# A change to a kernel

A Trainium2 kernel in raw Bass. Each change is traced through the code before it is run; then its result is given, and at the end why.

## The inputs

From the reference program:

~~~python
kernel_name = 'mk_decoder_postln_d1_seqx_r8_4dee4f'
~~~

The reference program's inputs, by name, type and shape:

~~~text
x: float32 [16, 56, 128]
ctx_768: float32 [16, 1500, 96]
L0_attn_in_proj_w: float32 [128, 288]
L0_attn_conv_w: float32 [4, 1, 288]
L0_attn_conv_b: float32 [288]
L0_attn_theta: float32 [1, 1, 32, 4, 4]
L0_attn_decay_slopes: float32 [28]
L0_attn_anchor_slopes: float32 [4]
L0_attn_score_scale: float32 [32]
L0_attn_deriv_logits: float32 [3]
L0_attn_norm_scale: float32 [32]
L0_attn_W_re: float32 [16, 4]
L0_attn_W_im: float32 [16, 4]
L0_attn_out_proj_w: float32 [128, 128]
L0_xattn_Wq: float32 [128, 128]
L0_xattn_bq: float32 [128]
L0_xattn_Wk: float32 [96, 128]
L0_xattn_bk: float32 [128]
L0_xattn_Wv: float32 [96, 128]
L0_xattn_bv: float32 [128]
L0_ffn_Wr: float32 [8, 128]
L0_ffn_br: float32 [8]
L0_ffn_W1: float32 [8, 512, 128]
L0_ffn_b1: float32 [8, 512]
L0_ffn_W2: float32 [8, 128, 512]
L0_ffn_b2: float32 [8, 128]
L0_ffn_gamma: float32 [128]
L0_ffn_beta: float32 [128]
~~~

## The kernel

This version passes the check below. Parts that the changes do not touch are left out, as marked.

~~~python
from contextlib import ExitStack
from math import log, pi, sqrt
import numpy as np
import concourse.bass as bass
from concourse import mybir
ALU = mybir.AluOpType
ACT = mybir.ActivationFunctionType
AX = mybir.AxisListType
F32 = mybir.dt.float32
F16 = mybir.dt.float16
U32 = mybir.dt.uint32
B, L, D = 16, 56, 128
K, H, M = 32, 4, 4
TAPS = 4
SK, DC = 1500, 96
E, F = 8, 512
T = B * L
HALVES = 2
HB = B // HALVES
HW = HB * L
PAIRS = B // 2
PT = 2 * L
PPH = PAIRS // HALVES
GAP = 64
GT = GAP + L
KP, KC = 125, 12
KR = 128
SN = 500
SB = SK // SN
# ... lines 30 to 32 left out
MAGIC = 1.5 * 2.0 ** 23
TURN = 6.283185
# ... lines 35 to 41 stand in the diff
    at, n = {}, 0
    for name, width in names:
        at[name] = (n, n + width)
        n += width
    return at, n
class Own:
    def __init__(self, eng, sem):
        self.eng, self.sem, self.base, self.n = eng, sem, 0, 0
    def turn(self, base):
        self.base, self.n = base, 0
    def mark(self, ins):
        ins.then_inc(self.sem, 1)
        self.n += 1
        return self.base + self.n
    def need(self, value):
        self.eng.wait_ge(self.sem, value)
def decoder_kernel(nc, x_T, x_tok, ctx, ctx_T, first, conv_w, small, w_1, w_2, out):
    with ExitStack() as stack:
        def sb(name, shape, dt=F32):
            return stack.enter_context(nc.sbuf_tensor(name, shape, dt))
        def sem(name):
            return stack.enter_context(nc.semaphore(name))
        bank = stack.enter_context(nc.psum_tensor("bank", [128, 8, 512], F32))
# ... lines 65 to 69 left out
        def par(name, rows=128):
            a, b = at1[name] if name in at1 else at2[name]
            return (first_sb if name in at1 else small_sb)[0:rows, a:b]
        ident = par("ident")
        w_conv = sb("w_conv", [128, 3, TAPS, D])
        w_blk = sb("w_blk", [128, 2 * M, D])
        w_rin = sb("w_rin", [128, 2 * M, H])
        time_w = sb("time_w", [128, L])
        reset = sb("reset", [128, M * HW])
        cst = sb("cst", [128, 4])
        sp = sb("sp", [128, 4])
# ... lines 81 to 91 stand in the diff
        turned_late = sb("turned_late", [128, 2 * T])
        x2T = turned_late[:, 0:T]
# ... lines 94 to 99 stand in the diff
        ph_0 = sb("ph_0", [128, M, HW])
        pc_0 = sb("pc_0", [128, M, HW])
        ph = [ph_0[:], turned_late[:, 0:M * HW].rearrange("p (m w) -> p m w", m=M)]
        pc = [pc_0[:], rows_late[:, 0:M * HW].rearrange("p (m w) -> p m w", m=M)]
        work = max((2 * M + 1) * HW, FC * PAIRS * HT)
        terms = sb("terms", [128, work])
        sums = sb("sums", [128, work])
        squares = sb("squares", [128, 2 * M * HW])
        y_gated = sb("y_gated", [128, HALVES, HW])
# ... lines 109 to 116 stand in the diff
        den = sb("den", [GT, 2])
        rden = sb("rden", [GT, 2])
        res = sb("res", [PT, D])
        x2_now = sb("x2_now", [PT, D])
        stat = sb("stat", [PT, PAIRS, 6])
# ... lines 122 to 128 stand in the diff
        w1l = sb("w1l", [128, 2, F], F16)
        w2h = sb("w2h", [128, 2, FC, D], F16)
        w2l = sb("w2l", [128, 2, FC, D], F16)
# ... lines 132 to 151 left out
        s_par = sem("small_params_loaded")
        s_xtok = sem("x_tokens_loaded")
        s_ctx = [sem(f"ctx_loaded_{s}") for s in range(2)]
        s_ctxT = [sem(f"ctxT_loaded_{s}") for s in range(2)]
# ... lines 156 to 160 left out
        s_xv = sem("values_read")
        s_sc = sem("scores_read")
        s_warm = sem("ones_for_warming")
# ... lines 164 to 166 left out
        s_sd = sem("small_dve")
        s_gate = sem("gate_read")
        s_phase = sem("phase_reduced")
# ... lines 170 to 173 left out
        s_re = sem("re_sums_done")
        s_ims = sem("im_sums_done")
        s_sq = sem("squares_done")
        s_blk = sem("group_weights_ready")
        s_y = sem("y_done")
        s_ss = sem("square_sums_done")
        s_v = sem("variance_ready")
        s_f = sem("factor_ready")
        s_yg = sem("y_gated_ready")
        s_o = sem("mix_out_done")
        s_var = sem("mix_variance_ready")
        s_rstd = sem("mix_rstd_ready")
        s_x1 = sem("x1_ready")
        s_x1t = sem("x1_turned")
# ... lines 188 to 195 stand in the diff
        a_res, a_rstd, a_x2 = sem("attended_stats_ready"), sem("attend_rstd_ready"), sem("x2_ready")
        a_x2t, a_x2T, a_x2s = sem("x2_turned"), sem("x2T_ready"), sem("x2_split")
# ... lines 198 to 212 left out
        s_store = sem("stored")
        block = stack.enter_context(nc.Block())
# ... lines 215 to 226 stand in the diff
            sp_.dma_start(first_sb[:], first).then_inc(s_in, 16)
            def taps(g):
                sp_.dma_start(convw_sb[:, g].rearrange("p k n -> p (k n)"),
                              conv_w[g * TAPS * D:(g + 1) * TAPS * D].partition_broadcast(128)).then_inc(s_cw[g], 16)
# ... lines 231 to 273 left out
            for half in range(HALVES):
# ... lines 275 to 278 left out
                sp_.dma_start(out[:, w, :], x1[:, w, :]).then_inc(s_store, 16)
            sp_.wait_ge(s_store, 16 * HALVES)
        @block.tensor
        def _(pe):
            def keep_warm(n, to=O_BANK[0]):
                for _ in range(n):
                    mm = pe.matmul(bank[:, to, 0:HW // 2], reset[:, 0:D], reset[:, 0:HW // 2], start=True,
# ... lines 286 to 292 stand in the diff
                pe.wait_ge(s_convw, (VALUE, SCORE, GATE).index(g) + 1)
                for k in range(TAPS):
                    mm = pe.matmul(bank[:, Z[c, g], 0:HW], w_conv[:, g, k, :],
                                   xpad[:, HB * c:HB * (c + 1), k:k + L], start=(k == 0), stop=(k == TAPS - 1))
# ... lines 297 to 304 stand in the diff
                    mm = pe.matmul(bank[:, Y_BANK[c], 0:HW], w_blk[:, j, :], sums[:, j * HW:(j + 1) * HW],
                                   start=(j == 0), stop=(j == 2 * M - 1))
                mm.then_inc(s_y, 1)
            def group_squares(c, first, last):
                for j in range(first, last):
# ... lines 310 to 316 stand in the diff
            def project_out(c):
                pe.wait_ge(s_yg, c + 1)
                for j in range(PPH):
# ... lines 320 to 428 stand in the diff
                    mm = pe.matmul(bank[:, n % 4, 0:HW], w[:, s, f * 128:(f + 1) * 128],
                                   x[:, c * HW:(c + 1) * HW], start=(k == 0), stop=(k == 2))
                mm.then_inc(m_l1, 1)
            def outs(e, s, n, last=False):
# ... lines 433 to 449 left out
                if last:
                    mm.then_inc(m_last, 1)
                elif n % 2:
                    mm.then_inc(m_l2, 1)
            def logits(i):
                return pe.matmul(bank[0:PT, 4, i * E:(i + 1) * E], x2T[:, i * PT:(i + 1) * PT], par("w_r"),
                                 start=True, stop=True)
            pe.wait_ge(m_wl, 1)
# ... lines 458 to 481 stand in the diff
                hidden(0, 0, n)
            pe.wait_ge(m_rw, 1)
            for i in range(PAIRS):
                mm = pe.transpose(bank[0:E, 4 + i // PPH, (i % PPH) * PT:(i % PPH + 1) * PT], rw[:, i, :],
                                  ident[0:PT, 0:PT])
            mm.then_inc(m_rt, 1)
            keep_warm(3, 7)
            for i in range(PAIRS):
                if i % PPH == 0:
                    pe.wait_ge(m_rwT, i // PPH + 1)
# ... lines 492 to 521 left out
        def _(act):
# ... lines 523 to 533 left out
            def read_values(c):
                act.wait_ge(s_z, Z[c, VALUE] + 1)
                nc.scalar.activation(xv[:, c, :], bank[:, Z[c, VALUE], 0:HW], ACT.Identity,
                                     bias=par("conv_b")[:, 0:1]).then_inc(s_xv, 1)
# ... lines 538 to 545 left out
            def read_gates(c):
                act.wait_ge(s_z, Z[c, GATE] + 1)
                gr = own.mark(nc.scalar.activation(xg[:, c, :], bank[:, Z[c, GATE], 0:HW], ACT.Identity,
                                                   bias=par("conv_b")[:, 1:2]))
                own.need(gr)
                nc.scalar.activation(gate[:, c, :], xg[:, c, :], ACT.Tanh, scale=0.5).then_inc(s_gate, 1)
            def angles(c):
                act.wait_ge(s_xv, c + 1)
                for k in range(2):
                    for m in (2 * k, 2 * k + 1):
                        ins = nc.scalar.activation(ph[c][:, m, :], xv[:, c, :], ACT.Identity, scale=theta_t[:, m:m + 1])
                    ins.then_inc(s_angle, 1)
            def cosines(c):
                for k in range(2):
                    m = slice(2 * k, 2 * k + 2)
                    act.wait_ge(s_phase, 2 * c + k + 1)
                    a = own.mark(nc.scalar.activation(pc[c][:, m, :], ph[c][:, m, :], ACT.Abs))
                    own.need(a)
                    nc.scalar.activation(pc[c][:, m, :], pc[c][:, m, :], ACT.Sin, scale=-TURN,
                                         bias=cst[:, C_HALFPI:C_HALFPI + 1]).then_inc(s_cos, 1)
            def sines(c):
                for k in range(2):
                    m = slice(2 * k, 2 * k + 2)
# ... lines 569 to 578 stand in the diff
                own.need(a)
                nc.scalar.activation(sc[:, c, :], sc[:, c, :], ACT.Exp, scale=-0.5,
                                     bias=cst[:, C_FACTOR:C_FACTOR + 1]).then_inc(s_f, 1)
            def inv_std(own_, var, tmp, to, done):
# ... lines 583 to 664 stand in the diff
                    act.wait_ge(m_b1, e + 1)
                act.wait_ge(m_l1, 8 * e + n + 1)
# ... lines 667 to 669 left out
            def relu_again(e, s, n, wait=True):
# ... lines 671 to 673 left out
                nc.scalar.activation(hid[:, n % 4, :], bank[:, n % 4, 0:HW], ACT.Relu, scale=1.0 / WS,
                                     bias=b1_now[:, s, f:f + 1]).then_inc(m_relu, 1)
# ... lines 676 to 735 left out
        def _(dve):
# ... lines 737 to 759 left out
            V.tensor_scalar(sp[:, 3:4], sp[:, 3:4], -1.0, None, ALU.mult).then_inc(s_sd, 1)
            V.tensor_tensor(sbias[:], par("conv_b")[:, 2:3], par("score_scale"), ALU.mult).then_inc(s_sd, 1)
# ... lines 762 to 768 left out
            fold(SCORE)
            fold(GATE)
# ... lines 771 to 786 stand in the diff
                V.tensor_scalar(sc[:, c, :], sc[:, c, :], 20.0, -20.0, ALU.min, ALU.max).then_inc(s_score, 1)
            def gates(c):
                dve.wait_ge(s_gate, c + 1)
                own.mark(V.scalar_tensor_tensor(gate[:, c, :], gate[:, c, :], 1.0, xg[:, c, :], ALU.add, ALU.mult))
# ... lines 791 to 813 left out
            def cos_terms(c, k):
                dve.wait_ge(s_cos, 2 * c + k + 1)
                dve.wait_ge(s_poly, c + 1)
                return own.mark(V.tensor_tensor(terms[:, k * W2:(k + 1) * W2].rearrange("p (m w) -> p m w", m=2),
                                                pc[c][:, 2 * k:2 * k + 2, :],
                                                poly[c].unsqueeze(1).broadcast_to([128, 2, HW]), ALU.mult))
            def sin_terms(c, k):
                dve.wait_ge(s_sin, 2 * c + k + 1)
                at = W + k * W2
                return own.mark(V.tensor_tensor(terms[:, at:at + W2].rearrange("p (m w) -> p m w", m=2),
                                                ph[c][:, 2 * k:2 * k + 2, :],
                                                poly[c].unsqueeze(1).broadcast_to([128, 2, HW]), ALU.mult))
# ... lines 826 to 847 stand in the diff
                                             ALU.max, ALU.mult))
                own.need(a)
                return own.mark(V.tensor_tensor(sc[:, c, :], sc[:, c, :], sc[:, c, :], ALU.mult))
            def split(which, e, s, turn, own_):
                raw = w_raw[:, s, which, :]
                high, low = ((w1h[:, s, :], w1l[:, s, :]),
                             (w2h[:, s].rearrange("p f d -> p (f d)"), w2l[:, s].rearrange("p f d -> p (f d)")))[which]
                dve.wait_ge(s_w[2 * which + s], turn)
                a = own_.mark(V.tensor_scalar(high, raw, WS, None, ALU.mult))
                own_.need(a)
                V.scalar_tensor_tensor(low, raw, WS, high, ALU.mult, ALU.subtract).then_inc(m_wl, 1)
            def variance(c):
                dve.wait_ge(s_ss, c + 1)
                own.need(dens[c])
                V.scalar_tensor_tensor(sc[:, c, :], bank[:, SS_BANK[c], 0:HW], 1.0 / (2 * H * M), sc[:, c, :],
                                       ALU.mult, ALU.add).then_inc(s_v, 1)
            def gated(c):
# ... lines 865 to 986 stand in the diff
                w = slice(c * PPH, (c + 1) * PPH)
                V.tensor_tensor(hl[:, s, f, w, 0:PT], hid[:, n % 4, :].rearrange("p (j t) -> p j t", j=PPH),
                                hh[:, s, f, w, 0:PT], ALU.subtract).then_inc(m_hl, 1)
            def add_outs(e, s, half):
                dve.wait_ge(m_l2, 2 * e + half + 3)
                dve.wait_ge(m_acc, 2 * e + half + 3)
                for j in range(PPH):
                    i = half * PPH + j
                    ins = V.scalar_tensor_tensor(acc[:, i, :], bank[0:PT, 4 + 2 * s + half, j * D:(j + 1) * D],
                                                 rws[:, i, bass.ds(e, 1)], acc[:, i, :], ALU.mult, ALU.add)
                ins.then_inc(m_acc, 1)
# ... lines 998 to 1004 stand in the diff
            weight_own = Own(dve, mo_v)
# ... lines 1006 to 1012 left out
            V.tensor_tensor(tsm[:, 0, :], top[:, :, 1], top[:, :, 0], ALU.subtract).then_inc(m_e, 1)
# ... lines 1014 to 1166 left out
def kernel(x, ctx_768, L0_attn_in_proj_w, L0_attn_conv_w, L0_attn_conv_b, L0_attn_theta, L0_attn_decay_slopes,
# ... lines 1168 to 1173 left out
    def f32(a):
        return np.asarray(a)
# ... lines 1176 to 1186 left out
    w_ri = np.concatenate([f32(L0_attn_W_re).reshape(H, M, H), f32(L0_attn_W_im).reshape(H, M, H)], axis=1)
    ns = f32(L0_attn_norm_scale).reshape(2, H, M).transpose(1, 0, 2).reshape(H, 2 * M)
    small = {
# ... lines 1190 to 1196 left out
        "norm_scale": np.tile(ns, (K, 1)),
        "w_ri": np.tile(w_ri.reshape(H, 2 * M * H), (K, 1)),
# ... lines 1199 to 1205 stand in the diff
        "w_r": f32(L0_ffn_Wr).T,
        "b_r": rows(L0_ffn_br),
# ... lines 1208 to 1233 left out
~~~

## The check

Each version is built for the chip and then run in the instruction-level simulator with its race detector on. The run must end, and the outputs must be finite and agree with the reference within bounds. A version can fail by a data race, a semaphore race, a deadlock, NaN or inf, wrong values, a read of memory that it has not written, or a refusal by the build. The simulator fills memory that was never written with NaN and refuses most reads of bytes that still belong to an earlier tile. The race detector takes semaphore waits and drains, with what follows from them, as order. Queue order serves between TensorE's matmuls and transposes, except in the row-tile case below; on another engine it does not order a compute instruction's write after an earlier compute instruction's read, whatever the distance. It also counts as data races, when nothing orders them, two engines on one PSUM bank and 32-partition quadrant, reads included; two matmuls from different row tiles of one tiling mode into one bank and quadrant; and two Pool instructions in which different Q7 cores both read or both write the same 16 partitions, the cores being counted from each operand's start partition. A wait on an engine's compute instruction covers its earlier compute instructions. Most reads of SBUF or PSUM bytes last written under another tensor's name are refused, padding included.

## Change 1, to the kernel above

~~~diff
--- before.py
+++ after.py
@@ -35,7 +35,7 @@
 LN_EPS = 1e-5
 V_DOWN = 20
 FIRST = [("w_in", 3 * D), ("conv_b", 3), ("theta", M), ("slope", 1), ("dist", L), ("score_scale", 1), ("deriv", 3)]
-SMALL = [("norm_scale", 2 * M), ("w_ri", 2 * M * H), ("group_mask", D), ("ident", D), ("w_out", D), ("w_q", D),
+SMALL = [("norm_scale", 2 * M), ("w_ri", 2 * M * H), ("group_mask", D), ("ident", D), ("w_out", D), ("w_qT", D),
          ("b_q", 1), ("w_k", DC + 1), ("w_v", D), ("w_r", E), ("b_r", E), ("gamma", D), ("beta", D), ("b_1", E * FC),
          ("b_2", D), ("iota", E)]
 def places(names):
@@ -81,11 +81,10 @@
         dsm = sb("dsm", [128, 12])
         theta_t = sb("theta_t", [128, M])
         sbias = sb("sbias", [128, 1])
-        qbias = sb("qbias", [128, 1])
+        qkbias = sb("qkbias", [DC + 1, 1])
         xpad = sb("xpad", [128, B, L + TAPS - 1])
         xtok = sb("xtok", [PT, PAIRS, D])
         x1 = sb("x1", [PT, PAIRS, D])
-        x1T = sb("x1T", [128, T])
         rows_late = sb("rows_late", [128, 2 * PAIRS * D])
         x2 = rows_late[0:PT, 0:PAIRS * D].rearrange("p (i d) -> p i d", i=PAIRS)
         x2b = rows_late[0:PT, PAIRS * D:].rearrange("p (i d) -> p i d", i=PAIRS)
@@ -94,6 +93,7 @@
         x2h = turned_late[:, T:T + T // 2].bitcast(F16)
         x2l = turned_late[:, T + T // 2:].bitcast(F16)
         xv = sb("xv", [128, HALVES, HW])
+        x1T = xv[:].rearrange("p c w -> p (c w)")
         xg = sb("xg", [128, HALVES, HW])
         sc = sb("sc", [128, HALVES, HW])
         gate = sb("gate", [128, HALVES, HW])
@@ -109,8 +109,8 @@
         poly = [sb("poly_0", [128, HW])[:], y_gated[:, 1, :]]
         ctx_slot = sb("ctx_slot", [KR, 2, 2, KC, DC])
         ctxT_slot = sb("ctxT_slot", [DC + 1, 2, 2, SK])
-        q_sb = sb("q_sb", [128, PT])
-        qk_sb = sb("qk_sb", [DC + 1, PT])
+        w_qk = sb("w_qk", [128, DC + 1])
+        qk_all = sb("qk_all", [DC + 1, T + GAP - L])
         neg_max = sb("neg_max", [128, 1])
         u_sb = sb("u_sb", [GT, DC + 1])
         uT_sb = sb("uT_sb", [DC + 1, PT])
@@ -122,7 +122,12 @@
         mv = sb("mv", [PT, PAIRS, 2])
         lnv = sb("lnv", [PT, PAIRS])
         rstd = sb("rstd", [PT, PAIRS])
+        attend_rstd = sb("attend_rstd", [PT, 1])
+        attend_lnv = sb("attend_lnv", [PT, 1])
+        attend_mv = sb("attend_mv", [PT, 2])
+        attend_stat = sb("attend_stat", [PT, 6])
         exp_sb = [squares[0:GT, s * SK:(s + 1) * SK] for s in range(2)]
+        squares_at = [squares[:], terms[:, 0:2 * M * HW]]
         expT_sb = ph_0[0:KP].rearrange("p m w -> p (m w)")[:, 0:KC * GT].rearrange("p (c q) -> p c q", c=KC)
         w_raw = sb("w_raw", [128, 2, 2, F])
         w1h = sb("w1h", [128, 2, F], F16)
@@ -188,8 +193,10 @@
         s_x1T = sem("x1T_ready")
         own_v, own_a = sem("vector_own"), sem("scalar_own")
         loop_v, loop_a, loop_g = sem("vector_attend_own"), sem("scalar_attend_own"), sem("gpsimd_attend_own")
-        a_q, a_qsb, a_qk, a_qksb = sem("q_done"), sem("q_read"), sem("qk_done"), sem("qk_read")
+        a_wqk, a_wqksb = sem("folded_query_weights_done"), sem("folded_query_weights_read")
+        a_qk, a_qksb = sem("qk_done"), sem("qk_read")
         a_s, a_max, a_exp, a_t = sem("scores_done"), sem("max_done"), sem("weights_done"), sem("weights_turned")
+        a_et0, s_yc = sem("first_turned_read"), sem("last_y_read")
         a_et, a_pv, a_u = sem("turned_read"), sem("context_sum_done"), sem("context_sum_read")
         a_ut, a_utsb, a_r = sem("context_sum_turned"), sem("context_sum_turned_read"), sem("values_done")
         a_vr, a_rden = sem("values_read_off_psum"), sem("inverse_sum_ready")
@@ -215,12 +222,16 @@
         VALUE, GATE, SCORE = range(3)
         Z_ORDER = [(0, VALUE), (0, SCORE), (1, VALUE), (1, SCORE), (0, GATE), (1, GATE)]
         Z = {cg: n for n, cg in enumerate(Z_ORDER)}
-        Y_BANK, SS_BANK, O_BANK, T_BANK = (6, 4), (7, 5), (3, 6), (6, 6)
+        Y_BANK, SS_BANK, O_BANK = (6, 7), (7, 7), (3, 7)
+        X1_PARTS = (range(0, 1), range(1, PPH), range(PPH, PAIRS))
+        T_BANK, QK_BANK = (4, 3, 7), (6, 5, 7)
+        SUM_BANK, TURN_BANK = 5, 6
         def part(e, n):
             return (n % FC, n // FC) if isinstance(e, int) and e in (0, E - 1) else (n // HALVES, n % HALVES)
         LAST_BANK = (6, 7, 0, 1)
         LAST_QUARTERS = tuple(range(2 * q, 2 * q + 2) for q in range(4))
         LAST_PARTS = (range(0, 2), range(2, PPH), range(PPH, PAIRS))
+        THIRD_BANK = [3 if i < PPH + 1 else 7 for i in range(PAIRS)]
         C_EPS, C_HALFPI, C_FACTOR, C_ONE = range(4)
         @block.sync
         def _(sp_):
@@ -286,7 +297,7 @@
                                    stop=True)
                 return mm
             pe.wait_ge(s_warm, 1)
-            keep_warm(4).then_inc(s_warm, 1)
+            keep_warm(7).then_inc(s_warm, 1)
             for c, g in Z_ORDER:
                 if g == VALUE:
                     pe.wait_ge(s_xT[c], 16)
@@ -297,8 +308,6 @@
                 mm.then_inc(s_z, 1)
             def group_sums(c, n):
                 pe.wait_ge(s_blk, 1)
-                if c and n == 0:
-                    pe.wait_ge(s_gate, 2)
                 for j in range(n * M, n * M + M):
                     if j % 2 == 0:
                         pe.wait_ge((s_re, s_ims)[n], 2 * c + (j % M) // 2 + 1)
@@ -310,7 +319,7 @@
                     if j % M == 0:
                         pe.wait_ge(s_sq, 2 * c + 1 + j // M)
                     mm = pe.matmul(bank[:, SS_BANK[c], 0:HW], par("group_mask"),
-                                   squares[:, j * HW:(j + 1) * HW],
+                                   squares_at[c][:, j * HW:(j + 1) * HW],
                                    start=(j == 0), stop=(j == 2 * M - 1))
                 if last == 2 * M:
                     mm.then_inc(s_ss, 1)
@@ -320,109 +329,114 @@
                     mm = pe.matmul(bank[0:PT, O_BANK[c], j * D:(j + 1) * D], y_gated[:, c, j * PT:(j + 1) * PT],
                                    par("w_out"), start=True, stop=True)
                 mm.then_inc(s_o, 1)
-            def turn_x1(c):
-                pe.wait_ge(s_x1, c + 1)
-                for j in range(PPH):
-                    mm = pe.transpose(bank[:, T_BANK[c], j * PT:(j + 1) * PT], x1[:, c * PPH + j, :],
-                                      ident[0:PT, 0:PT])
+            def turn_x1(n):
+                pe.wait_ge(s_x1, n + 1)
+                for j in X1_PARTS[n]:
+                    k = j - X1_PARTS[n][0]
+                    mm = pe.transpose(bank[:, T_BANK[n], k * PT:(k + 1) * PT], x1[:, j, :], ident[0:PT, 0:PT])
                 mm.then_inc(s_x1t, 1)
-            pe.wait_ge(s_phase, 1)
-            keep_warm(8, to=SS_BANK[0])
-            group_sums(0, 0)
-            group_sums(0, 1)
-            group_squares(0, 0, 2 * M)
-            group_sums(1, 0)
-            project_out(0)
-            group_sums(1, 1)
-            def query(i):
-                pe.matmul(bank[:, 7, 0:PT], par("w_q"), x1T[:, bass.ds(i * PT, PT)],
-                          start=True, stop=True).then_inc(a_q, 1)
-            def query_keys(i):
-                pe.wait_ge(a_qsb, i + 1)
-                pe.matmul(bank[0:DC + 1, 7, 128:128 + PT], par("w_k"), q_sb[:], start=True, stop=True).then_inc(a_qk, 1)
-            def scores(i, s, turn):
-                pe.wait_ge(a_qksb, i + 1)
-                pe.wait_ge(s_ctxT[s], turn)
+            def query_keys(n):
+                pe.wait_ge(s_x1T, n + 1)
+                a, b = X1_PARTS[n][0] * PT, (X1_PARTS[n][-1] + 1) * PT
+                pe.matmul(bank[0:DC + 1, QK_BANK[n], 0:b - a], w_qk[:], x1T[:, a:b], start=True,
+                          stop=True).then_inc(a_qk, 1)
+            def scores(i):
+                s = i % 2
+                pe.wait_ge(a_qksb, 1 if i == 0 else 2 if i < PPH else 3)
+                pe.wait_ge(s_ctxT[s], 32 * (i // 2 + 1))
                 for n in range(SB):
                     for j, rows in ((0, GAP), (1, L)):
-                        mm = pe.matmul(bank[j * GAP:j * GAP + rows, n, 0:SN], qk_sb[:, j * L:j * L + rows],
+                        at = i * PT + j * L
+                        mm = pe.matmul(bank[j * GAP:j * GAP + rows, n, 0:SN], qk_all[:, at:at + rows],
                                        ctxT_slot[:, s, j, n * SN:(n + 1) * SN], start=True, stop=True)
                 mm.then_inc(a_s, 1)
-            def turn_weights(s, third):
+            def turn_weights(i, third):
+                if third == 2 and THIRD_BANK[i] == 3:
+                    pe.wait_ge(a_et0, i + 1)
+                to = (3, 4, THIRD_BANK[i])[third]
                 for c in range(4 * third, 4 * third + 4):
-                    mm = pe.transpose(bank[0:KP, 3 + third, (c % 4) * GT:(c % 4 + 1) * GT],
-                                      exp_sb[s][:, c * KP:(c + 1) * KP], ident[0:GT, 0:GT])
+                    mm = pe.transpose(bank[0:KP, to, (c % 4) * GT:(c % 4 + 1) * GT],
+                                      exp_sb[i % 2][:, c * KP:(c + 1) * KP], ident[0:GT, 0:GT])
                 mm.then_inc(a_t, 1)
-            def context_sum(i, s, turn):
-                pe.wait_ge(a_et, 3 * i + 3)
-                pe.wait_ge(s_ctx[s], turn)
+            def context_sum(i):
+                s = i % 2
+                if i:
+                    pe.wait_ge(a_vr, i)
+                pe.wait_ge(a_et0, i + 1)
+                pe.wait_ge(a_et, 2 * i + 2)
+                pe.wait_ge(s_ctx[s], 32 * (i // 2 + 1))
                 for c in range(KC):
                     for j, rows in ((0, GAP), (1, L)):
-                        mm = pe.matmul(bank[j * GAP:j * GAP + rows, 6, 0:DC],
+                        mm = pe.matmul(bank[j * GAP:j * GAP + rows, SUM_BANK, 0:DC],
                                        expT_sb[:, c, j * GAP:j * GAP + rows], ctx_slot[0:KP, s, j, c, :],
                                        start=(c == 0), stop=(c == KC - 1))
                 mm.then_inc(a_pv, 1)
             def turn_sum(i):
+                if i:
+                    pe.wait_ge(a_x2T, i)
                 pe.wait_ge(a_u, i + 1)
-                pe.transpose(bank[0:DC + 1, 7, 256:256 + GT], u_sb[:], ident[0:GT, 0:GT]).then_inc(a_ut, 1)
+                pe.transpose(bank[0:DC + 1, TURN_BANK, 256:256 + GT], u_sb[:], ident[0:GT, 0:GT]).then_inc(a_ut, 1)
             def values(i):
                 pe.wait_ge(a_utsb, i + 1)
-                pe.matmul(bank[0:PT, 6, 128:128 + D], uT_sb[:], par("w_v", DC + 1), start=True,
+                pe.matmul(bank[0:PT, SUM_BANK, 128:128 + D], uT_sb[:], par("w_v", DC + 1), start=True,
                           stop=True).then_inc(a_r, 1)
             def turn_x2(i):
                 pe.wait_ge(a_x2, i + 1)
-                pe.transpose(bank[:, 7, 384:384 + PT], x2_now[:], ident[0:PT, 0:PT]).then_inc(a_x2t, 1)
-            def attend_turn(i, s, ctxT_next, ctx_last, stage=2, more=True, last=False):
-                if stage:
-                    if stage == 1:
-                        turn_x1(1)
-                        pe.wait_ge(s_x1T, 2)
-                    if stage == 2:
-                        pe.wait_ge(a_vr, i - 1)
-                    context_sum(i - 1, 1 - s, ctx_last)
+                pe.transpose(bank[:, TURN_BANK, 384:384 + PT], x2_now[:], ident[0:PT, 0:PT]).then_inc(a_x2t, 1)
+            def attend_turn(i):
                 pe.wait_ge(a_exp, i + 1)
-                if not last:
-                    scores(i + 1, 1 - s, ctxT_next)
-                if more:
-                    if stage == 2:
-                        pe.wait_ge(a_x2T, i - 1)
-                    query(i + 2)
-                if more:
-                    query_keys(i + 2)
-                turn_weights(s, 0)
-                turn_weights(s, 1)
-                if stage:
-                    if more:
-                        pe.wait_ge(a_qksb, i + 3)
+                if i + 1 < PAIRS:
+                    scores(i + 1)
+                if i == 1:
+                    pe.wait_ge(s_yc, 1)
+                    group_squares(1, 0, 2 * M)
+                if i:
+                    context_sum(i - 1)
+                if i == 2:
+                    turn_x1(2)
+                turn_weights(i, 0)
+                turn_weights(i, 1)
+                if i == 2:
+                    query_keys(2)
+                if i:
                     turn_sum(i - 1)
-                turn_weights(s, 2)
-                if stage:
+                turn_weights(i, 2)
+                if i == 0:
+                    group_sums(1, 1)
+                if i:
                     values(i - 1)
-                if stage == 2:
+                if i >= 2:
                     turn_x2(i - 2)
-            group_squares(1, 0, 2)
+                if i == 1:
+                    project_out(1)
+            pe.wait_ge(s_par, 16)
+            pe.matmul(bank[:, 7, 0:DC + 1], par("w_qT"), par("w_k"), start=True, stop=True)
+            pe.matmul(bank[0:DC + 1, 7, 128:129], par("w_k"), par("b_q"), start=True, stop=True).then_inc(a_wqk, 1)
+            pe.wait_ge(s_xv, 1)
+            pe.wait_ge(s_phase, 1)
+            keep_warm(10, 0)
+            group_sums(0, 0)
+            pe.wait_ge(a_wqksb, 2)
+            group_squares(0, 0, M)
+            keep_warm(4, 0)
+            group_sums(0, 1)
+            keep_warm(3, 0)
+            group_squares(0, M, 2 * M)
+            keep_warm(7, 0)
+            pe.wait_ge(s_sc, 2)
+            project_out(0)
+            keep_warm(6, 0)
+            pe.wait_ge(s_gate, 2)
             turn_x1(0)
-            group_squares(1, 2, 4)
-            pe.wait_ge(s_x1T, 1)
-            query(0)
-            group_squares(1, 4, 6)
             query_keys(0)
-            group_squares(1, 6, 2 * M)
             pe.wait_ge(s_ones, 1)
-            scores(0, 0, 32)
-            query(1)
-            project_out(1)
+            scores(0)
+            turn_x1(1)
             query_keys(1)
-            pe.wait_ge(a_qksb, 2)
-            keep_warm(3)
-            attend_turn(0, 0, 32, None, stage=0)
-            pe.wait_ge(a_qksb, 3)
-            attend_turn(1, 1, 64, 32, stage=1)
-            with pe.Fori(1, PAIRS // 2 - 1) as t:
-                attend_turn(2 * t, 0, 32 * t + 32, 32 * t)
-                attend_turn(2 * t + 1, 1, 32 * t + 64, 32 * t + 32)
-            attend_turn(PAIRS - 2, 0, 16 * PAIRS, 16 * PAIRS - 32, more=False)
-            attend_turn(PAIRS - 1, 1, None, 16 * PAIRS, more=False, last=True)
+            pe.wait_ge(s_v, 1)
+            group_sums(1, 0)
+            for i in range(PAIRS):
+                attend_turn(i)
             def hidden(e, s, n):
                 f, c = part(e, n)
                 for k, (w, x) in enumerate(((w1h, x2h), (w1h, x2l), (w1l, x2h))):
@@ -458,24 +472,23 @@
             pe.wait_ge(a_x2s, PAIRS)
             hidden(0, 0, 0)
             hidden(0, 0, 1)
-            pe.wait_ge(a_vr, PAIRS - 1)
-            context_sum(PAIRS - 1, 1, 16 * PAIRS)
+            context_sum(PAIRS - 1)
             pe.wait_ge(a_x2T, PAIRS - 1)
             turn_x2(PAIRS - 2)
             hidden(0, 0, 2)
-            keep_warm(2, 5)
+            keep_warm(2, 7)
             pe.wait_ge(a_x2T, PAIRS)
             turn_sum(PAIRS - 1)
             hidden(0, 0, 3)
             values(PAIRS - 1)
             for i in range(PAIRS - 1):
                 logits(i)
-            keep_warm(2, 5)
+            keep_warm(2, 7)
             turn_x2(PAIRS - 1)
-            keep_warm(1, 5)
+            keep_warm(1, 7)
             pe.wait_ge(a_x2T, PAIRS + 1)
             logits(PAIRS - 1).then_inc(m_log, 1)
-            keep_warm(2, 5)
+            keep_warm(2, 7)
             pe.wait_ge(a_x2s, 2 * PAIRS)
             for n in range(4, 8):
                 pe.wait_ge(m_relu, n - 3)
@@ -569,10 +582,11 @@
                     nc.scalar.activation(ph[c][:, m, :], ph[c][:, m, :], ACT.Sin, scale=TURN).then_inc(s_sin, 1)
             def square(c, n):
                 act.wait_ge((s_re, s_ims)[n], 2 * c + 2)
-                if c:
-                    act.wait_ge(s_ss, c)
                 w = slice(n * M * HW, (n + 1) * M * HW)
-                nc.scalar.activation(squares[:, w], sums[:, w], ACT.Square).then_inc(s_sq, 1)
+                nc.scalar.activation(squares_at[c][:, w], sums[:, w], ACT.Square).then_inc(s_sq, 1)
+            def last_y():
+                act.wait_ge(s_y, 4)
+                nc.scalar.copy(y_gated[:, 1, :], bank[:, Y_BANK[1], 0:HW]).then_inc(s_yc, 1)
             def factor(c):
                 act.wait_ge(s_v, c + 1)
                 a = own.mark(nc.scalar.activation(sc[:, c, :], sc[:, c, :], ACT.Ln, scale=2.0 ** -V_DOWN))
@@ -583,82 +597,91 @@
                 a = own_.mark(nc.scalar.activation(tmp, var, ACT.Ln, bias=cst[0:PT, C_EPS:C_EPS + 1]))
                 own_.need(a)
                 nc.scalar.activation(to, tmp, ACT.Exp, scale=-0.5).then_inc(done, 1)
-            def mix_inv_std(c):
-                w = slice(c * PPH, (c + 1) * PPH)
-                act.wait_ge(s_var, c + 1)
+            def mix_inv_std(n):
+                w = slice(X1_PARTS[n][0], X1_PARTS[n][-1] + 1)
+                act.wait_ge(s_var, n + 1)
                 inv_std(own, mv[:, w, 1], lnv[:, w], rstd[:, w], s_rstd)
-            def x1T_copy(c):
-                act.wait_ge(s_x1t, c + 1)
-                nc.scalar.copy(x1T[:, c * HW:(c + 1) * HW], bank[:, T_BANK[c], 0:HW]).then_inc(s_x1T, 1)
+            def x1T_copy(n):
+                act.wait_ge(s_x1t, n + 1)
+                a, b = X1_PARTS[n][0] * PT, (X1_PARTS[n][-1] + 1) * PT
+                nc.scalar.copy(x1T[:, a:b], bank[:, T_BANK[n], 0:b - a]).then_inc(s_x1T, 1)
+            def folded_query_weights():
+                act.wait_ge(a_wqk, 1)
+                nc.scalar.copy(w_qk[:], bank[:, 7, 0:DC + 1]).then_inc(a_wqksb, 1)
+                nc.scalar.activation(qkbias[:], bank[0:DC + 1, 7, 128:129], ACT.Copy, scale=1.0 / sqrt(D)
+                                     ).then_inc(a_wqksb, 1)
+            def queried_keys(n):
+                act.wait_ge(a_qk, n + 1)
+                a, b = X1_PARTS[n][0] * PT, (X1_PARTS[n][-1] + 1) * PT
+                nc.scalar.activation(qk_all[:, a:b], bank[0:DC + 1, QK_BANK[n], 0:b - a], ACT.Identity,
+                                     bias=qkbias[:], scale=1.0 / sqrt(D)).then_inc(a_qksb, 1)
+            loop = Own(act, loop_a)
+            def weights_exp(i):
+                s = i % 2
+                act.wait_ge(a_max, i + 1)
+                nc.scalar.activation(exp_sb[s].rearrange("q (n k) -> q n k", n=SB), bank[0:GT, 0:SB, 0:SN], ACT.Exp,
+                                     bias=neg_max[0:GT, :], accum_out=den[:, s:s + 1]).then_inc(a_exp, 1)
+            def turned_copy(i):
+                act.wait_ge(a_t, 3 * i + 1)
+                nc.scalar.copy(expT_sb[:, 0:4, :], bank[0:KP, 3, 0:4 * GT].rearrange("p (c q) -> p c q", c=4)
+                               ).then_inc(a_et0, 1)
+            def turned_sum(i):
+                act.wait_ge(a_ut, i + 1)
+                nc.scalar.copy(uT_sb[:].rearrange("d (j l) -> d j l", j=2),
+                               bank[0:DC + 1, TURN_BANK, 256:256 + 2 * GAP]
+                               .rearrange("d (j l) -> d j l", j=2)[:, :, 0:L]).then_inc(a_utsb, 1)
+            def attended_inv_std(i):
+                act.wait_ge(a_res, i + 1)
+                inv_std(loop, attend_mv[:, 1:2], attend_lnv[:], attend_rstd[:], a_rstd)
+            def attend_turn(i):
+                if i == 2:
+                    mix_inv_std(2)
+                if i + 1 < PAIRS:
+                    weights_exp(i + 1)
+                if i == 1:
+                    factor(1)
+                if i == 2:
+                    x1T_copy(2)
+                turned_copy(i)
+                if i == 0:
+                    square(1, 1)
+                    last_y()
+                if i == 2:
+                    queried_keys(2)
+                if i:
+                    turned_sum(i - 1)
+                    attended_inv_std(i - 1)
             read_values(0)
             angles(0)
             read_scores(0)
-            read_values(1)
             exponentials(0)
-            angles(1)
             act.preload_act_table_set("trig_and_small")
             cosines(0)
             sines(0)
+            read_values(1)
+            angles(1)
             read_scores(1)
+            folded_query_weights()
             cosines(1)
             sines(1)
+            square(0, 0)
             act.preload_act_table_set("exp_and_others")
             exponentials(1)
-            square(0, 0)
+            read_gates(0)
             square(0, 1)
-            read_gates(0)
             read_gates(1)
             act.preload_act_table_set("natural_log_exp_and_others")
             factor(0)
+            mix_inv_std(0)
+            mix_inv_std(1)
+            x1T_copy(0)
+            queried_keys(0)
+            x1T_copy(1)
+            queried_keys(1)
             square(1, 0)
-            square(1, 1)
-            mix_inv_std(0)
-            x1T_copy(0)
-            loop = Own(act, loop_a)
-            def queries(i):
-                act.wait_ge(a_q, i + 1)
-                nc.scalar.activation(q_sb[:], bank[:, 7, 0:PT], ACT.Identity, bias=qbias[:],
-                                     scale=1.0 / sqrt(D)).then_inc(a_qsb, 1)
-            def weights_exp(i, s):
-                act.wait_ge(a_max, i + 1)
-                nc.scalar.activation(exp_sb[s].rearrange("q (n k) -> q n k", n=SB), bank[0:GT, 0:SB, 0:SN], ACT.Exp,
-                                     bias=neg_max[0:GT, :], accum_out=den[:, s:s + 1]).then_inc(a_exp, 1)
-            def turned_sum(i):
-                act.wait_ge(a_ut, i + 1)
-                nc.scalar.copy(uT_sb[:].rearrange("d (j l) -> d j l", j=2),
-                               bank[0:DC + 1, 7, 256:256 + 2 * GAP].rearrange("d (j l) -> d j l", j=2)[:, :, 0:L]
-                               ).then_inc(a_utsb, 1)
-            def attended_inv_std(i):
-                act.wait_ge(a_res, i + 1)
-                inv_std(loop, mv[:, 0, 1:2], lnv[:, 0:1], rstd[:, 0:1], a_rstd)
-            def attend_turn(i, s, first=False, second=False, more=True, last=False):
-                if second:
-                    x1T_copy(1)
-                if more:
-                    queries(i + 2)
-                if not last:
-                    weights_exp(i + 1, 1 - s)
-                act.wait_ge(a_t, 3 * i + 1)
-                nc.scalar.copy(expT_sb[:, 0:4, :], bank[0:KP, 3, 0:4 * GT].rearrange("p (c q) -> p c q", c=4)
-                               ).then_inc(a_et, 1)
-                if not first:
-                    turned_sum(i - 1)
-                    attended_inv_std(i - 1)
-            act.wait_ge(s_sd, 4)
-            queries(0)
-            factor(1)
-            queries(1)
-            weights_exp(0, 0)
-            mix_inv_std(1)
-            attend_turn(0, 0, first=True)
-            attend_turn(1, 1, second=True)
-            with act.Fori(1, PAIRS // 2 - 1) as t:
-                loop.turn(2 * t - 1)
-                attend_turn(2 * t, 0)
-                attend_turn(2 * t + 1, 1)
-            loop.turn(PAIRS - 3)
-            attend_turn(PAIRS - 2, 0, more=False)
-            attend_turn(PAIRS - 1, 1, more=False, last=True)
+            weights_exp(0)
+            for i in range(PAIRS):
+                attend_turn(i)
             def relu(e, s, n):
                 f, c = part(e, n)
                 if n == 0:
@@ -771,16 +794,18 @@
             own.need(1)
             dve.wait_ge(s_warm, 2)
             own.mark(V.memset(reset[:].rearrange("p (n l) -> p n l", l=L)[:, :, 0:1], 0.0))
-            dve.wait_ge(s_par, 16)
-            V.tensor_scalar(qbias[:], par("b_q"), 1.0 / sqrt(D), None, ALU.mult).then_inc(s_sd, 1)
-            a = own.mark(V.tensor_tensor(w_rin[:], par("w_ri").rearrange("p (j h) -> p j h", j=2 * M),
-                                         par("norm_scale").unsqueeze(2).broadcast_to([128, 2 * M, H]), ALU.mult))
-            own.need(a)
-            for j in range(2 * M):
-                ins = V.tensor_tensor(w_blk[:, j, :].rearrange("p (k h) -> p k h", k=K),
-                                      w_rin[:, j, :].unsqueeze(1).broadcast_to([128, K, H]),
-                                      par("group_mask").rearrange("p (k h) -> p k h", k=K), ALU.mult)
-            ins.then_inc(s_blk, 1)
+            def group_weights(first, last):
+                if first == 0:
+                    dve.wait_ge(s_par, 16)
+                    a = own.mark(V.tensor_tensor(w_rin[:], par("w_ri").rearrange("p (j h) -> p j h", j=2 * M),
+                                                 par("norm_scale").unsqueeze(2).broadcast_to([128, 2 * M, H]), ALU.mult))
+                    own.need(a)
+                for j in range(first, last):
+                    ins = V.tensor_tensor(w_blk[:, j, :].rearrange("p (k h) -> p k h", k=K),
+                                          w_rin[:, j, :].unsqueeze(1).broadcast_to([128, K, H]),
+                                          par("group_mask").rearrange("p (k h) -> p k h", k=K), ALU.mult)
+                if last == 2 * M:
+                    ins.then_inc(s_blk, 1)
             W = M * HW
             def clip(c):
                 dve.wait_ge(s_sc, c + 1)
@@ -826,22 +851,21 @@
             def scan(at, k):
                 w = slice(at + k * W2, at + (k + 1) * W2)
                 return V.tensor_tensor_scan(sums[:, w], reset[:, 0:W2], terms[:, w], 0.0, ALU.mult, ALU.add)
-            def scan_re(c, terms_ready):
-                for k in range(2):
-                    own.need(terms_ready[k])
-                    if c and k == 0:
-                        dve.wait_ge(s_y, 2 * c - 1)
-                        dve.wait_ge(s_sq, 2 * c - 1)
-                    scan(0, k).then_inc(s_re, 1)
+            def scan_re(c, k):
+                own.need(terms_ready[c][k])
+                if c and k == 0:
+                    dve.wait_ge(s_y, 1)
+                    dve.wait_ge(s_sq, 1)
+                scan(0, k).then_inc(s_re, 1)
+            def scan_weights():
                 return own.mark(V.tensor_tensor_scan(sums[:, 2 * W:2 * W + HW], reset[:, 0:HW],
                                                      terms[:, 2 * W:2 * W + HW], 0.0, ALU.mult, ALU.add))
-            def scan_im(c, sines_ready, ks=(0, 1)):
-                for k in ks:
-                    own.need(sines_ready[k])
-                    if c and k == 0:
-                        dve.wait_ge(s_y, 2 * c)
-                        dve.wait_ge(s_sq, 2 * c)
-                    scan(W, k).then_inc(s_ims, 1)
+            def scan_im(c, k):
+                own.need(sines_ready[c][k])
+                if c and k == 0:
+                    dve.wait_ge(s_y, 2)
+                    dve.wait_ge(s_sq, 2)
+                scan(W, k).then_inc(s_ims, 1)
             def denominator(c, weights_summed):
                 own.need(weights_summed)
                 a = own.mark(V.tensor_scalar(sc[:, c, :], sums[:, 2 * W:2 * W + HW], 1e-4, sqrt(LN_EPS),
@@ -865,122 +889,129 @@
                 dve.wait_ge(s_f, c + 1)
                 a = own.mark(V.tensor_tensor(gate[:, c, :], gate[:, c, :], sc[:, c, :], ALU.mult))
                 own.need(a)
-                V.tensor_tensor(y_gated[:, c, :], bank[:, Y_BANK[c], 0:HW], gate[:, c, :], ALU.mult).then_inc(s_yg, 1)
+                if c:
+                    dve.wait_ge(s_yc, 1)
+                V.tensor_tensor(y_gated[:, c, :], y_gated[:, 1, :] if c else bank[:, Y_BANK[0], 0:HW], gate[:, c, :],
+                                ALU.mult).then_inc(s_yg, 1)
             def mixed(c):
                 w = slice(c * PPH, (c + 1) * PPH)
                 dve.wait_ge(s_o, c + 1)
                 a = own.mark(V.tensor_tensor(x1[:, w, :], bank[0:PT, O_BANK[c], 0:PPH * D]
                                              .rearrange("p (j d) -> p j d", j=PPH), xtok[:, w, :], ALU.add))
                 own.need(a)
-                for j in range(c * PPH, (c + 1) * PPH):
-                    a = own.mark(V.bn_stats(stat[:, j, :], x1[:, j, :]))
-                own.need(a)
-                for j in range(c * PPH, (c + 1) * PPH):
-                    ins = V.bn_aggr(mv[:, j, :], stat[:, j, :])
-                ins.then_inc(s_var, 1)
-            def mixed_norm(c):
-                dve.wait_ge(s_rstd, c + 1)
-                for j in range(c * PPH, (c + 1) * PPH):
+                for n in (2,) if c else (0, 1):
+                    for j in X1_PARTS[n]:
+                        a = own.mark(V.bn_stats(stat[:, j, :], x1[:, j, :]))
+                    own.need(a)
+                    for j in X1_PARTS[n]:
+                        ins = V.bn_aggr(mv[:, j, :], stat[:, j, :])
+                    ins.then_inc(s_var, 1)
+            def mixed_norm(n):
+                dve.wait_ge(s_rstd, n + 1)
+                for j in X1_PARTS[n]:
                     ins = V.tensor_scalar(x1[:, j, :], x1[:, j, :], mv[:, j, 0:1], rstd[:, j:j + 1],
                                           ALU.subtract, ALU.mult)
                 ins.then_inc(s_x1, 1)
+            terms_ready, sines_ready = ([None, None], [None, None]), ([None, None], [None, None])
             phases(0, 0, between=lambda: clip(0))
             phases(0, 1)
             weights(0)
-            terms_ready = [cos_terms(0, 0)]
+            group_weights(0, 4)
+            terms_ready[0][0] = cos_terms(0, 0)
+            group_weights(4, 2 * M)
+            terms_ready[0][1] = cos_terms(0, 1)
+            sines_ready[0][:] = sin_terms(0, 0), sin_terms(0, 1)
             phases(1, 0)
             phases(1, 1)
-            terms_ready.append(cos_terms(0, 1))
-            sines_ready = [sin_terms(0, 0), sin_terms(0, 1)]
-            b = scan_re(0, terms_ready)
+            scan_re(0, 0)
+            scan_re(0, 1)
+            dens = [scan_weights()]
             clip(1)
-            scan_im(0, sines_ready)
-            dens = [denominator(0, b)]
+            scan_im(0, 0)
+            scan_im(0, 1)
+            dens[0] = denominator(0, dens[0])
+            gates(0)
             weights(1)
-            terms_ready = [cos_terms(1, 0), cos_terms(1, 1)]
-            sines_ready = [sin_terms(1, 0), sin_terms(1, 1)]
-            gates(0)
-            b = scan_re(1, terms_ready)
             variance(0)
-            scan_im(1, sines_ready, [0])
+            terms_ready[1][0] = cos_terms(1, 0)
             gated(0)
-            scan_im(1, sines_ready, [1])
+            terms_ready[1][1] = cos_terms(1, 1)
             dve.wait_ge(s_xtok, 16)
             mixed(0)
-            dens.append(denominator(1, b))
+            sines_ready[1][0] = sin_terms(1, 0)
             mixed_norm(0)
+            mixed_norm(1)
             gates(1)
-            split(0, 0, 0, 16, own)
+            sines_ready[1][1] = sin_terms(1, 1)
+            scan_re(1, 0)
+            scan_re(1, 1)
+            dens.append(scan_weights())
             V.memset(carrier[:], 0.0).then_inc(a_x2T, 1)
             loop = Own(dve, loop_v)
-            def query_keys(i):
-                dve.wait_ge(a_qk, i + 1)
-                V.tensor_copy(qk_sb[:], bank[0:DC + 1, 7, 128:128 + PT]).then_inc(a_qksb, 1)
             def maximum(i):
                 dve.wait_ge(a_s, i + 1)
                 V.tensor_reduce(neg_max[0:GT, :], bank[0:GT, 0:SB, 0:SN], AX.XY, ALU.max,
                                 negate=True).then_inc(a_max, 1)
             def x2T_copy(i):
                 dve.wait_ge(a_x2t, i + 1)
-                V.tensor_copy(x2T[:, bass.ds(i * PT, PT)], bank[:, 7, 384:384 + PT]).then_inc(a_x2T, 1)
-            def inverse(i, s):
+                V.tensor_copy(x2T[:, i * PT:(i + 1) * PT], bank[:, TURN_BANK, 384:384 + PT]).then_inc(a_x2T, 1)
+            def inverse(i):
+                s = i % 2
                 dve.wait_ge(a_exp, i + 1)
                 V.reciprocal(rden[:, s:s + 1], den[:, s:s + 1]).then_inc(a_rden, 1)
-            def sum_copy(i, s):
+            def sum_copy(i):
+                s = i % 2
                 dve.wait_ge(a_rden, i + 1)
                 dve.wait_ge(a_pv, i + 1)
-                V.tensor_scalar(u_sb[:, 0:DC], bank[0:GT, 6, 0:DC], rden[:, s:s + 1], None, ALU.mult).then_inc(a_u, 1)
+                V.tensor_scalar(u_sb[:, 0:DC], bank[0:GT, SUM_BANK, 0:DC], rden[:, s:s + 1], None,
+                                ALU.mult).then_inc(a_u, 1)
             def turned_copy(i):
                 for n in (1, 2):
                     dve.wait_ge(a_t, 3 * i + n + 1)
-                    V.tensor_copy(expT_sb[:, 4 * n:4 * n + 4, :], bank[0:KP, 3 + n, 0:4 * GT]
+                    V.tensor_copy(expT_sb[:, 4 * n:4 * n + 4, :], bank[0:KP, 4 if n == 1 else THIRD_BANK[i], 0:4 * GT]
                                   .rearrange("p (c q) -> p c q", c=4)).then_inc(a_et, 1)
-            def attended(i, check=True):
+            def attended(i):
                 dve.wait_ge(a_r, i + 1)
-                V.tensor_tensor(res[:], bank[0:PT, 6, 128:128 + D],
-                                x1[:, bass.ds(i, 1), :].rearrange("p i d -> p (i d)"), ALU.add).then_inc(a_vr, 1)
+                V.tensor_tensor(res[:], bank[0:PT, SUM_BANK, 128:128 + D], x1[:, i, :], ALU.add).then_inc(a_vr, 1)
                 dve.wait_ge(a_vr, i + 1)
-                a = loop.mark(V.bn_stats(stat[:, 0, :], res[:]))
+                a = loop.mark(V.bn_stats(attend_stat[:], res[:]))
                 loop.need(a)
                 V.tensor_copy(carrier[:, 0:1], cst[:, 0:1])
-                V.bn_aggr(mv[:, 0, :], stat[:, 0, :]).then_inc(a_res, 1)
+                V.bn_aggr(attend_mv[:], attend_stat[:]).then_inc(a_res, 1)
+                if 4 <= i < 7:
+                    split((0, 1, 0)[i - 4], (0, 0, 1)[i - 4], (0, 0, 1)[i - 4], 16, own)
                 dve.wait_ge(a_rstd, i + 1)
-                if check:
+                if i:
                     dve.wait_ge(a_x2t, i)
                     dve.wait_ge(a_x2s, 2 * i - 1)
-                V.tensor_scalar(x2_now[:], res[:], mv[:, 0, 0:1], rstd[:, 0:1], ALU.subtract,
+                V.tensor_scalar(x2_now[:], res[:], attend_mv[:, 0:1], attend_rstd[:], ALU.subtract,
                                 ALU.mult).then_inc(a_x2, 1)
-            def attend_turn(i, s, stage=2, more=True, last=False):
-                if not last:
+            def attend_turn(i):
+                if i == 2:
+                    mixed(1)
+                if i + 1 < PAIRS:
                     maximum(i + 1)
-                inverse(i, s)
-                if stage:
-                    sum_copy(i - 1, 1 - s)
-                if more:
-                    query_keys(i + 2)
+                if i == 0:
+                    scan_im(1, 0)
+                    scan_im(1, 1)
+                    dens[1] = denominator(1, dens[1])
+                if i == 1:
+                    variance(1)
+                if i == 2:
+                    mixed_norm(2)
+                inverse(i)
+                if i:
+                    sum_copy(i - 1)
+                if i == 1:
+                    gated(1)
                 turned_copy(i)
-                if stage == 2:
+                if i >= 2:
                     x2T_copy(i - 2)
-                if stage:
-                    attended(i - 1, stage == 2)
-            query_keys(0)
-            variance(1)
-            split(1, 0, 0, 16, own)
-            gated(1)
+                if i:
+                    attended(i - 1)
             maximum(0)
-            query_keys(1)
-            mixed(1)
-            mixed_norm(1)
-            attend_turn(0, 0, stage=0)
-            split(0, 1, 1, 16, own)
-            attend_turn(1, 1, stage=1)
-            with dve.Fori(1, PAIRS // 2 - 1) as t:
-                loop.turn(2 * t - 1)
-                attend_turn(2 * t, 0)
-                attend_turn(2 * t + 1, 1)
-            loop.turn(PAIRS - 3)
-            attend_turn(PAIRS - 2, 0, more=False)
-            attend_turn(PAIRS - 1, 1, more=False, last=True)
+            for i in range(PAIRS):
+                attend_turn(i)
             def hidden_low(e, s, n):
                 f, c = part(e, n)
                 dve.wait_ge(m_relu, 8 * e + n + 1)
@@ -998,7 +1029,7 @@
             hidden_low(0, 0, 0)
             hidden_low(0, 0, 1)
             x2T_copy(PAIRS - 2)
-            sum_copy(PAIRS - 1, 1)
+            sum_copy(PAIRS - 1)
             attended(PAIRS - 1)
             x2T_copy(PAIRS - 1)
             hidden_low(0, 0, 2)
@@ -1199,7 +1230,7 @@
         "group_mask": (group[:, None] == group[None]).astype(np.float32),
         "ident": np.eye(128, dtype=np.float32),
         "w_out": f32(L0_attn_out_proj_w),
-        "w_q": f32(L0_xattn_Wq),
+        "w_qT": f32(L0_xattn_Wq).T,
         "b_q": f32(L0_xattn_bq)[:, None],
         "w_k": np.concatenate([f32(L0_xattn_Wk), f32(L0_xattn_bk)[None]]).T,
         "w_v": pad(np.concatenate([f32(L0_xattn_Wv), f32(L0_xattn_bv)[None]])),
~~~

### Trace

1. Hunks in order.
- Constants: `w_q` becomes `w_qT`, same width.
- SBUF: `x1T`, `q_sb`, `qk_sb`, `qbias` go. `x1T` is now a view of `xv`. `w_qk`, `qk_all`, `qkbias` and `attend_*` are new. `squares_at[1]` views `terms`.
- Semaphores: `a_q`, `a_qsb` out; `a_wqk`, `a_wqksb`, `a_et0`, `s_yc` in.
- Banks: Y (6,7), SS (7,7), O (3,7), T (4,3,7), QK (6,5,7), SUM 5, TURN 6, `THIRD_BANK` 3 then 7.
- TensorE, ScalarE and VectorE: the prologue is reordered, the pair loop unrolled, and batch half 1's mix moved into turns 0 to 2.
- Tail: `context_sum(PAIRS - 1)`, with `keep_warm` on bank 7.
- Host: `L0_xattn_Wq.T`.

2. Space. Removed per partition: 3584+448+448+4 = 4484 B. Added: 3616+388+4+4+4+8+24 = 4048 B. The total shrinks, small padding aside.

3. Algebra. `matmul(bank[:, 7, 0:DC + 1], par("w_qT"), par("w_k"))` gives Wq·w_k, [128, 97]. Used as stationary operand it gives w_kᵀWqᵀx, the old product. `qkbias` is w_kᵀb_q/√D, and the scale is applied once. The shapes 97×336 and 97×448 fit a bank.

4. `x1T` over `xv`: can a copy overwrite live values? `x1T_copy(0)` waits `s_x1t` 1, which follows `s_x1` 1 from `mixed_norm(0)`. VectorE issues that after `weights(1)` and `cos_terms(1,1)` (whose wait on `s_poly` 2 comes first). `angles(1)` was consumed through `s_phase`. Parts cover 0:112, 112:448 and 448:896, all inside `xv`.

5. `terms` as squares. `square(1,0)` writes 0:1792 after `s_re` 4, when both `scan_re(1,·)` have read it. `square(1,1)` writes 1792:3584 after `s_ims` 4. `scan_weights` reads beyond 3584. On VectorE, `cos_terms(1,0)` overwrites what `scan_re(0,·)` read. `own.need(weights_summed)` in `denominator(0)` covers those scans, and its second `own.need(a)` covers `scan_im(0,1)` for `sin_terms(1,·)`.

6. `sums`. `scan_re(1,0)` waits `s_y` 1 and `s_sq` 1; `scan_im(1,0)` waits 2 and 2. These match the first and second `group_sums` and squares.

7. `gates(0)` now follows `denominator(0)`, so `own.need(dens[0])` no longer covers it. Does `gated(0)` read `gate` stale? It waits `s_f` 1, which ScalarE raises after `s_v` 1, raised by `variance(0)`, a VectorE instruction issued after `gates(0)`. Ordered.

8. Prologue on TensorE.
- Bank 7 holds the folded weights; `wait_ge(a_wqksb, 2)` precedes `group_squares(0, 0, M)`.
- `keep_warm(·, 0)` follows `s_xv` 1, the reader of bank 0.
- `project_out(0)` on bank 3 follows `s_sc` 2.
- `turn_x1(0)` on bank 4 follows `s_gate` 2.
- `query_keys(0)` on bank 6 follows `s_yg` 1, which ends the Y read.
- `turn_x1(1)` on bank 3 follows `s_x1` 2, later than the read in `mixed(0)`.
- `query_keys(1)` on bank 5 is after the gates.
- `group_sums(1, 0)` on bank 7 follows `s_v` 1.

The bank-6 group stays open across squares in 7 and warming in 0. Other banks' `start` flags do not touch it, since the Trainium skill's PSUM page limits the clear to the one bank written.

9. Prologue progress. ScalarE's `square(0,0)` needs `s_re` 2, issued before `clip(1)`. `exponentials(1)` needs `clip(1)`. `gates(0)` needs `read_gates(0)`, after those exponentials. `variance(0)` needs `s_ss` 1, fed by `square(0,1)`. No cycle.

10. Turn 0. TensorE waits `a_exp` 1, writes `scores(1)` to banks 0 to 2, then weights to 3 and 4. Both banks' ScalarE readers precede `a_qksb` 2. The third goes to bank 3 after `a_et0` 1. ScalarE's `turned_copy(0)` precedes its wait on `s_ims` 4. VectorE runs `maximum(1)` and then `scan_im(1,·)`. `group_sums(1, 1)` brings `s_y` to 4, and `last_y` raises `s_yc`. Nothing else wrote bank 7 between the two halves of that group.

11. `last_y` writes `y_gated[:, 1, :]`, which is `poly[1]`. Its last reader `sin_terms(1,1)` precedes `scan_im(1,·)`, hence `s_y` 4. `gated(1)` waits `s_yc` before its in-place product; both inputs start at partition 0.

12. Turn 1. `scores(2)`; `s_yc` 1; `group_squares(1, 0, 2 * M)` waits `s_sq` 3 and 4. `context_sum(0)` waits `a_et0` 1 and `a_et` 2, two per pair now, `2 * i + 2`. VectorE: `maximum(2)`, `variance(1)`, `inverse(1)`, `sum_copy(0)`, `gated(1)` on `s_f` 2. ScalarE reaches `factor(1)` after `weights_exp(2)`, which `maximum(2)` already released. `project_out(1)` on bank 7 waits `s_yg` 2, past the variance read.

13. Turn 2. `mixed(1)` gives `s_var` 3, then `mix_inv_std(2)`, and `mixed_norm(2)` gives `s_x1` 3. TensorE has issued `scores(3)` and `context_sum(1)` before `turn_x1(2)`. `query_keys(2)` reuses bank 7 after `s_x1T` 3. `scores(4)` in turn 3 waits `a_qksb` 3. The 64-column read for pair 3 ends at 400, below 448.

14. Steady state, turn 5. `turn_weights(5,2)` goes to bank 7, last read by `queried_keys(2)` before `a_qksb` 3. In turn 6, `context_sum(5)` waits `a_et0` 6 and `a_et` 12, so banks 3, 4 and 7 are free. On bank 6, `turn_sum(4)` waits `a_x2T` 4, meaning copy 2 is done; `values(4)` waits `a_utsb` 5 before `turn_x2(3)`. On bank 5, `context_sum(4)` waits `a_vr` 4. `den`: `weights_exp(i+2)` waits `a_max`, issued after `inverse(i)`. VectorE's `res` and `attend_mv` are rewritten after the `a_x2t` wait in `x2T_copy(i-1)`, past the last normalise.

15. Tail. `context_sum(7)` waits `a_vr` 7, `a_et0` 8, `a_et` 16 and `s_ctx[1]` 128. Bank 7 warming follows `a_et` 16. `hidden(0,0,0)` on bank 0 follows `a_exp` 8. Splits at i = 4, 5, 6 issue (0,0,0), (1,0,0), (0,1,1) as before. `loop` marks count from 1 without `turn`.

16. Removed waits. `act.wait_ge(s_sd, 4)` and its fourth increment leave together; other printed increments come earlier. VectorE's `s_par` wait moves into `group_weights(0, 4)`, ahead of its first use there, and TensorE gains its own.

17. Sync queue loads. `scores(i+1)` now precedes `context_sum(i-1)`. Could a transposed-context load sit behind a wait on that sum? If loads go transposed first, load k+1 follows only a wait on sum k-2, done a turn earlier. The opposite order on one queue would close a cycle. Lines 231 to 273 are left out, so this stays unresolved.

18. Weighing. No printed line gives a race, stale read or cycle. The riskiest new access is bank 7, which in turn holds folded weights, squares, Y, squares, mix output, turned x1, queried keys and turned weights; `a_wqksb`, `s_v`, `s_yc`, `s_yg`, `s_x1`, `s_x1T` and `a_qksb` close each hand-over. The residual risk is a deadlock through the unseen load order. The forecast is a pass.

Verdict before the run: it passes the check (chance of passing: 77 in 100).

### Result

The version passed the check. It also gave the right result on a Trainium2 chip.

## Why change 1 passed

A near version failed with a data race:

~~~text
RaceCondition: Single-core race (core 0)
READ(reset) without proper synchronization with prior op WRITE(reset) which is DVE instruction #22, but this READ is only synchronized with DVE instructions through #21.
Prior Instruction I-1940 : DVE Memset wait:S[ones_for_warming]>=2 out=[dt.float32@reset_set:[[1792, 128], [56, 32]]] mode=Const constant=0  update:S[vector_own]++1
Current Instruction I-248 :  PE Matmult wait:S[values_read]>=1 out=[dt.float32@bank_set:[[4096, 128], [1, 224]]] in=[dt.float32@reset_set:[[1792, 128], [1, 224]], dt.float32@reset_set:[[1792, 128], [1, 128]]] start_tensor_calc=True stop_tensor_calc=True tile_size=(128, 128) tile_position=(0, 0) 
~~~

From that version to this one:

~~~diff
--- before.py
+++ after.py
@@ -414,4 +414,5 @@
             pe.matmul(bank[0:DC + 1, 7, 128:129], par("w_k"), par("b_q"), start=True, stop=True).then_inc(a_wqk, 1)
             pe.wait_ge(s_xv, 1)
+            pe.wait_ge(s_phase, 1)
             keep_warm(10, 0)
             group_sums(0, 0)
~~~

The easiest place to break is the warming operand `reset`, not a bank. `keep_warm` reads `reset[:, 0:D]` and `reset[:, 0:HW // 2]`. VectorE rewrites one column in each 56 with `own.mark(V.memset(reset[:]...[:, :, 0:1], 0.0))`, after waiting `s_warm` 2, which the first warming raises. That wait orders the memset after the first reads. The second warming, `keep_warm(10, 0)`, must in turn be ordered after the memset.

The change rebuilds this prologue. `pe.wait_ge(s_xv, 1)` frees bank 0 from `read_values(0)`, but it is a ScalarE increment and says nothing about that memset. The near version had only this wait there. Its message names VectorE's Memset I-1940 as instruction #22 and the PE Matmult I-248, synchronized only through #21.

The one line that differs is `pe.wait_ge(s_phase, 1)`. `phases(0, 0, ...)` is called after the memset on VectorE, and the stated check rule is that a wait on an engine's compute instruction covers its earlier compute instructions. The body of `phases` is left out, so its increment is inferred from the name `phase_reduced` and from the passing run. The old prologue kept the same wait before `keep_warm(8, to=SS_BANK[0])`.

On the partitions that are read next (0 to 119), the warming results in bank 0 are overwritten by `scores(0)` with `start=True`. The near version's race therefore likely changes no output on a chip (not run).

The trace in hindsight. The forecast was right. Steps 4 to 15 carried it with real hand-overs of banks and aliased buffers, and their numbers recount correctly. Step 8 cleared the second warming by its output bank alone ("follows `s_xv` 1, the reader of bank 0"). It never asked who last wrote the operand `reset`, and step 16 does not list the moved `s_phase` wait, so the line that closes the riskiest read went unnamed. Step 18 ranked bank 7 first instead.

Step 7 misstates the change: `gates(0)` already followed `denominator(0)` in the old order, so `own.need(dens[0])` did not cover it there either. Its conclusion, that `s_f` 1 orders `gated(0)`, holds. Step 17 rested on left-out sync-queue lines; the pass settles that the load order does not deadlock.

To carry over. When a reordered prologue moves dummy warming matmuls, check the last writer of their SBUF operand as well as the last reader of their output bank. A wait on one engine's read of the bank does not cover another engine's memset of the operand, unless the reading engine's own earlier waits cover that memset.
